# A change to a kernel

A Trainium2 kernel in raw Bass. Each change is traced through the code before it is run; then its result is given, and at the end why.

## The inputs

From the reference program:

~~~python
kernel_name = 'mk_macaron_d1_jaxref_r8_3e8491'
~~~

The reference program's inputs, by name, type and shape:

~~~text
L0_attn_x: float32 [8, 256, 256]
L0_attn_wq_idx: float32 [256, 2048]
L0_attn_wk_idx: float32 [256, 128]
L0_attn_w_iw: float32 [256, 16]
L0_attn_wq: float32 [256, 2048]
L0_attn_wk: float32 [256, 128]
L0_attn_wv: float32 [256, 128]
L0_attn_wo: float32 [2048, 256]
L0_ffn_gate_w: float32 [256, 8]
L0_ffn_w_gate: float32 [8, 256, 176]
L0_ffn_w_up: float32 [8, 256, 176]
L0_ffn_w_down: float32 [8, 176, 256]
L0_ffn_sw_gate: float32 [256, 352]
L0_ffn_sw_up: float32 [256, 352]
L0_ffn_sw_down: float32 [352, 256]
~~~

## The kernel

This version passes the check below. Parts that the changes do not touch are left out, as marked.

~~~python
import numpy as np
import concourse.bass as bass
import concourse.mybir as mybir
from collections import Counter
from contextlib import ExitStack
T = 2048
D = 256
DW = D + 2
NG = 4
GT = 512
NH = 16
NE = 8
HE = 176
NT = 39
NX = 7
BLOCK = 2432
PLACES = ([4608 + BLOCK * e for e in range(8)], [0, 2432, 4864, 8192, 10624, 13056, 16384, 18816])
ROOM = 2176
SPARE = NE * ROOM
CLEAR = 9
CLEARS = -(-(SPARE // 128 + 1) // CLEAR)
BATCHES = (((0, 1), (2, 3)), ((0, 1), (2,), (3,)))
NEG = -1e30
MARK = -3e38
SCALE = float(128) ** -0.5
EPS = 1e-5
TILES = [(b, h, 384 * b + 128 * h, 128 * (h + 1)) for b in range(2) for h in range(2)]
def order():
    def bring(*names):
        return [("bring", q) for q in names]
    def split(eh, el, *names):
        return [("split", q, eh, el) for q in names]
    def high(*names):
        return [("hi", q, "act") for q in names]
    def low(*names):
        return [("lo", q, "dve") for q in names]
    def lifts(*names):
        return [("lift", q) for q in names if q[3]]
    def centre(key, g, at, *engines):
        k = 4 // len(engines)
        return [("centre", key, g, at, eng, k * i, k) for i, eng in enumerate(engines)]
    def part(n, q):
        return ("ex", n, q // 2, q % 2)
    def scatters(n, *groups):
        return [st for r in range(2) for g in groups for st in
                [("tag", n, g)] * r + [("scatter", n, i, r) for i in range(4 * g, 4 * g + 4)]]
    def marks(n, *groups):
        return [("mark", n, g, 0) for g in groups]
    def spread(n, g, r):
        return [("scatter", n, i, r) for i in range(4 * g, 4 * g + 4)]
# ... lines 51 to 80 left out
    def prefetch(n):
        return [("fetch", n, j) for j in range(NX - 1)]
    parts = [part(0, q) for q in range(16)]
    yield from [("load", q) for q in ("x0", "x1", "gw", "ident", "iw")]
    yield from bring(("sh", 0, 0)) + [("load", "x2"), ("load", "upper"), ("load", "row"), ("load", "x3")]
    yield from bring(("sh", 0, 1), ("sh", 0, 2), *parts)
    yield ("warm", 40)
    yield from [("stats", "m0", 0, 4, 0), ("stats", "m0", 4, 4, 4), ("rough", "m0", 0, 8, 0), ("moments", "m0", 0, 8, 0)]
    yield from centre("m0", 1, 4, "dve") + centre("m0", 0, 0, "act") + [("gates",), ("stats", "m0", 8, 4, 8)]
    yield from [("flip", "m0", 1, 4, 5), ("flip", "m0", 0, 6, 7), ("logits", 0, 1, 1), ("logits", 0, 0, 3)]
    yield from [("blank", 0), ("stats", "m0", 12, 4, 12), ("unturn", 0, 1, 1), ("unturn", 0, 0, 3)]
    yield from high(*(("sh", 0, i) for i in range(3)), *parts[0:3]) + [("pick", 0, 0), ("sel", 0, 0), ("shift", 0, 0), ("warm", 12)]
    yield from [("count", 0, 0, 3), ("place", 0, 0, 3), ("choose", 0, 0)] + marks(0, 0, 1) + spread(0, 0, 0) + spread(0, 1, 0)
    yield from high(*parts[3:9]) + [("warm", 20), ("rough", "m0", 8, 8, 8), ("moments", "m0", 8, 8, 8)]
    yield from centre("m0", 3, 12, "dve") + centre("m0", 2, 8, "act")
    yield from [("flip", "m0", 3, 4, 5), ("flip", "m0", 2, 6, 7), ("logits", 0, 3, 4), ("logits", 0, 2, 5)]
    yield from [("mark", 0, 0, 1)] + spread(0, 0, 1) + low(*(("sh", 0, i) for i in range(3)))
    yield from [("unturn", 0, 3, 4), ("unturn", 0, 2, 5), ("pick", 0, 1), ("sel", 0, 1), ("shift", 0, 1), ("gu", 0, 0, 0)]
    yield from [("mark", 0, 1, 1)] + spread(0, 1, 1) + [("count", 0, 1, 6), ("place", 0, 1, 6), ("choose", 0, 1)]
    yield from marks(0, 2, 3) + scatters(0, 2, 3)
    def fill1(s, late):
        if (s, late) == (1, 0):
            yield ("tables", 0)
        elif (s, late) == (2, 0):
            yield from [("zfill", 0), ("offs", 0, 7)]
        o, p, q = (0, 0, 2, 4, 6, 8, 11, 14, 16, 16)[s:s + 3]
        if late:
            yield from low(*parts[p:min(q, 9)]) + split("act", "dve", *parts[max(p, 9):max(q, 9)])
        else:
            yield from lifts(*parts[o:p])
        if (s, late) == (7, 1):
            yield from prefetch(0)
    yield from shared(0, [0, 1], fill1, 1)
    def fill2(j):
        names = [("sm", 1)] + [("wqi", k) for k in range(4)]
        if j >= 6 and j % 4 == 2:
            i = (j - 6) // 4
            if i and i <= len(names):
                yield from split("pool", "pool", names[i - 1])
            if i < len(names):
                yield from bring(names[i])
        if j == 27:
            yield from [("read", 0, 0, r) for r in range(2)]
    yield from sparse(0, fill2)
    yield from [("sum", 0, 0, 0), ("sum", 0, 0, 1)]
    yield from [(p, "a", 0, 4, 0) for p in ("stats", "rough", "moments")] + centre("a", 0, 0, "act") + [("gain", 0, 1, 0)]
    def weigh(name):
        return bring(name) + split("pool", "pool", name)
    def fill3(s, late):
        if (s, late) == (0, 0):
            yield from bring(("sm", 0))
        elif (s, late) == (1, 0):
            yield ("flip", "a", 0, 6, 7)
        elif (s, late) == (3, 0):
            yield ("gain", 0, 1, 1)
        elif (s, late) == (4, 1):
            yield from split("pool", "pool", ("sm", 0)) + weigh(("wqi", 4))
        elif (s, late) == (5, 1):
            yield from weigh(("wqi", 5)) + [("gain", 0, 3, 0)]
    yield from shared(0, [3, 2], fill3)
    yield from [("gain", 0, 2, 0), ("gain", 0, 3, 1), ("gain", 0, 2, 1)]
    yield ("attention",)
    yield from [("project", 0, 0), ("iw", 0), ("qi", 0, 0)]
    def early(h):
        if h in (5, 9):
            yield ("stats", "a", h - 1, 4, h - 1)
        if h == 10:
            yield ("rough", "a", 4, 8, 4)
        if h == 11:
            yield ("moments", "a", 4, 8, 4)
        if h == 12:
            yield from centre("a", 1, 4, "act")
        if h == 13:
            yield ("flip", "a", 1, 3, 4)
        if h == 14:
            yield from centre("a", 2, 8, "act")
        if h in (0, 3, 6):
            yield from weigh((("wqi", 6), ("wqi", 7), ("sm", 2))[h // 3])
        if h in (9, 11, 13):
            yield from weigh(("wq", (h - 9) // 2))
        if h == 14:
            yield from weigh(("wo", 0))
    for h in range(NH):
        if h + 1 < NH:
            yield ("qi", 0, h + 1)
        yield ("l", 0, h)
        yield from early(h)
    left = []
    def begin_topk(g):
        left.extend((what, g, b, r) for b in range(2) for what, r in [("best", r) for r in range(4)] + [("mask", 0)])
        return [("causal", g, 0), ("causal", g, 1)]
    def drip(k):
        out = left[:k]
        del left[:k]
        return out
    nextq = [0]
    def ahead_to(U):
        while nextq[0] <= min(U, 63):
            yield ("q", nextq[0])
            nextq[0] += 1
    yield from begin_topk(0)
    yield from [("project", 0, 1), ("iw", 1), ("qi", 1, 0)]
    for h in range(NH):
        if h + 1 < NH:
            yield ("qi", 1, h + 1)
        yield ("l", 1, h)
        if h % 3 != 2:
            yield from drip(1)
        if h % 3 == 1:
            yield from weigh((("wq", "wo")[h // 3 % 2], (3, 1, 4, 2, 5)[h // 3]))
        if h in (2, 5, 8):
            yield (("stats", "rough", "moments")[h // 3], "a", 12, 4, 12)
        if h == 14:
            yield ("flip", "a", 2, 3, 4)
    yield from begin_topk(1)
    yield ("project", 1, 0)
    yield from ahead_to(0)
    yield from [("project", 0, 2), ("iw", 2), ("qi", 2, 0)]
    yield from ahead_to(1)
    yield from [("l", 2, 0), ("qi", 2, 1), ("l", 2, 1)]
    later = scatters(1, 0, 1)
    def prepare(U):
        stats = lambda g, i: [("stats", "m1", 4 * g + 2 * i, 2, 4 * g + 2 * i)]
        rest = lambda g, p: [(p, "m1", 4 * g, 4, 4 * g)]
        half = lambda g, i: [("half", "m1", g, i, 5)]
        first, third = [], []
        for g, begin, step in ((0, 20, 1), (1, 35, 1), (2, 51, 0)):
            chain = [stats(g, 0), stats(g, 1), rest(g, "rough"), rest(g, "moments")]
            for i, stage in enumerate(chain):
                if U == begin + (i if step else i // 2):
                    third += stage
        for g, begin in ((0, 24), (1, 39), (2, 53)):
            if U in (begin, begin + 1):
                third += centre("m1", g, 4 * g, "act", "act")[U - begin:U - begin + 1]
        for g, begin in ((0, 33), (1, 41), (2, 55)):
            if U in (begin, begin + 1):
                third += half(g, U - begin)
        if U in (43, 44):
            first.append(("logits", 1, U - 43, 5))
        elif U == 57:
            first.append(("logits", 1, 2, 5))
        if U in (44, 57):
            third.append(("pick", 1, U // 57))
        elif U in (45, 58):
            third += [("sel", 1, U // 58), ("shift", 1, U // 58)]
        elif U in (46, 59):
            third += [("count", 1, U // 59, 5), ("place", 1, U // 59, 5)]
        elif U == 47:
            third += [("choose", 1, 0)] + marks(1, 0, 1)
        elif U == 60:
            third += [("choose", 1, 1)] + marks(1, 2)
            later.extend(scatters(1, 2))
        if U == 31:
            third.append(("blank", 1))
        elif 32 <= U < 40:
            third += [("clear", k) for k in (2 * U - 64, 2 * U - 63) if k < CLEARS]
        elif U == 62:
            third += bring(*(part(1, q) for q in range(6)))
        if U >= 47:
            third += later[:2]
            del later[:2]
        for i in range(3):
            if U == 32 + i:
                third += bring(("sh", 1, i))
            elif U == 37 + 3 * i:
                third.append(("hi", ("sh", 1, i), "act"))
            elif U == 38 + 3 * i:
                third.append(("lo", ("sh", 1, i), "dve"))
        return first, third
    for U in range(64):
        g, u = divmod(U, 16)
        gi, hi = divmod(U + 34, 16)
        idx = gi < NG
        first, third = prepare(U)
        if 0 < u < 14 and idx:
            yield ("qi", gi, hi)
        elif idx and (u == 15 or U == 16):
            yield ("qi", gi, hi - 1)
        yield ("scores", U)
        yield from first
        if u == 15 and g + 1 < NG:
            yield ("project", 1, g + 1)
        if u == 14 and g < 2:
            yield ("flip", "q", g + 1, 3, 4)
        if U >= 3:
            yield ("wo", U - 3)
        if u == 1:
            if U > 1:
                yield ("pv", U - 2)
            yield ("values", g)
        if idx:
            if u == 14:
                yield from [("project", 0, gi), ("iw", gi)]
            elif u == 15:
                yield ("l", gi, 0)
            elif u == 0:
                if U:
                    yield ("l", gi, 1)
                yield ("qi", gi, 2)
            else:
                yield ("l", gi, hi)
        if 0 < u < 14 and U < 32 or u == 15 or U in (32, 33, 49):
            yield from ahead_to(U + 2 if U < 33 else U + 3)
        yield ("scale", U)
        if (U % 4 != 3 or U >= 32) and u < 13:
            yield from drip(1)
        if U >= 2 and u != 1:
            yield ("pv", U - 2)
        if U == 13:
            yield ("flip", "a", 3, 1, 2)
        if U:
            yield ("flip_p", U - 1)
        yield from ahead_to(U + 2 if U < 32 else U + 3)
        if idx and u == 0:
            yield ("l", gi, 2)
        if U < 3:
            yield from weigh(("wo", 3 + U))
        elif U < 5:
            yield from weigh(("wq", 3 + U))
        elif U < 7:
            yield from weigh(("wo", 1 + U))
        if U == 8:
            yield from centre("a", 3, 12, "act")
        if u == 10 and g < 2:
            yield from centre("q", g + 1, 4 * g + 4, "act")
        if u == 13 and g < 2:
            yield from begin_topk(g + 2)
        yield from third
    yield from [("wo", 61), ("pv", 62), ("flip_p", 63), ("wo", 62), ("pv", 63), ("wo", 63)]
    yield ("second",)
    yield from bring(*(part(1, q) for q in range(6, 16))) + later
    def fill4(s, late):
        if (s, late) == (0, 0):
            yield from [(p, "m1", 12, 4, 12) for p in ("stats", "rough", "moments")] + centre("m1", 3, 12, "dve", "act")
        elif (s, late) == (2, 0):
            yield from [("flip", "m1", 3, 6, 7)]
        elif (s, late) == (3, 0):
            yield from [("logits", 1, 3, 6), ("pick", 1, 2), ("sel", 1, 2)]
        elif (s, late) == (3, 1):
            yield ("shift", 1, 2)
        elif (s, late) == (4, 1):
            yield from [("count", 1, 2, 7), ("place", 1, 2, 7), ("choose", 1, 2)] + marks(1, 3) + scatters(1, 3)
            yield ("tables", 1)
        elif (s, late) == (6, 0):
            yield ("offs", 1, 6)
        names = [part(1, q) for q in range(16)]
        o, p, q = (0, 0, 0, 2, 4, 4, 6, 9, 12, 14, 16, 16, 16)[s:s + 3]
        if late:
            yield from split("act", "dve", *names[p:q])
        else:
            yield from lifts(*names[o:p])
        if (s, late) == (9, 1):
            yield from prefetch(1)
    yield from shared(1, [0, 1, 2], fill4)
    def fill5(j):
        if j in (25, 35):
            yield from [("read", 1, g, r) for g in ((0, 1) if j == 25 else (2,)) for r in range(2)]
        elif j == 39:
            yield ("store", 0, 0)
        if 28 <= j < NT:
            yield sums.pop(0)
    sums = [("sum", 1, g, *divmod(i, 4)) for g in range(2) for i in range(8)]
    yield from sparse(1, fill5)
    yield from [("read", 1, 3, 0), ("read", 1, 3, 1)] + sums + [("store", 1, 0), ("sum", 1, 2, 0), ("sum", 1, 2, 1), ("store", 2, 0)]
    def fill6(s, late):
        if (s, late) == (4, 0):
            yield from [("sum", 1, 3, 0), ("sum", 1, 3, 1)]
    yield from shared(1, [3], fill6)
    yield from [("store", 3, 0), ("store", 3, 1)]
def buffer(key, g):
    return {"m0": (0, 1, 2, 3), "a": (1, 1, 1, 1), "q": (4, 4, 4, 4), "m1": (1, 5, 0, 6)}[key][g]
def slot(key, g):
    return {"m0": (0, 2, 1, 3), "a": (0, 1, 1, 1), "q": (0, 0, 0, 1), "m1": (4, 5, 0, 1)}[key][g]
def turned(which, g):
    return "q" if which and g in (1, 2) else "a"
def task(st):
    n, g, i = st[1:4]
    return 3 * ((0, 1, 3, 2), (0, 1, 2, 3))[n][g] + i
def banks(st):
    kind = st[0]
    if kind == "flip":
        return st[3:5]
    if kind == "half":
        return (st[4],)
    if kind in ("logits", "unturn"):
        return (st[3],)
    if kind == "count":
        return (st[3],)
    if kind == "offs":
        return (st[2],)
    if kind == "gu":
        c = task(st)
        return (c % 2, 2 + c % 2)
    if kind in ("turn_x", "hidden", "turn_g", "sink"):
        return ({"turn_x": 0, "hidden": 2, "turn_g": 4, "sink": 6}[kind] + st[2] % 2,)
    if kind == "project":
        return ((3 if st[2] < 3 else 0, 4 if st[2] == 0 else 0)[st[1]],)
    if kind == "q":
        return (5 if st[1] < 4 else 0,)
    if kind == "qi":
        return ((0, 5)[st[2] % 2] if st[1] < 2 else 0,)
    if kind in ("l", "scores"):
        return (1, 2)
    if kind == "iw":
        return (1,)
    if kind in ("values", "flip_p"):
        return (3, 4)
    if kind == "pv":
        return (5,)
    return ()
def tally(stages):
    n, at, whole = Counter(), {}, {}
    for st in stages:
        at[st] = dict(n)
        kind = st[0]
        n[kind] += 1
        for b in banks(st):
            n["bank", b] += 1
        if kind in ("split", "hi"):
            n["hi", st[2]] += 1
        if kind in ("split", "lo"):
            n["lo", st[3 if kind == "split" else 2]] += 1
        if kind in ("flip", "half"):
            n["turned"] += 2 if kind == "flip" else 1
            n["flipped", buffer(st[1], st[2])] = n["turned"]
        if kind == "centre":
            n["xn", st[4]] += 1
            n["read", st[3]] = (n["read", st[3]] or ()) + ((st[4], n["xn", st[4]]),)
        if kind == "down" and st[3] == 2 or kind == "sum":
            n["xres"] += 2 if kind == "down" else 1
            if kind == "down":
                n["emptied", 4], n["emptied", 5] = n["xres"] - 1, n["xres"]
            whole[st[1], st[2]] = n["xres"]
        if kind == "wo" and st[1] % 16 >= 14:
            n["xres"] += 1
            n["emptied", 6 + st[1] % 2] = n["xres"]
            whole["a", st[1] // 16] = n["xres"]
    return at, whole
class Lane:
    def __init__(self, e):
        self.e, self.had = e, {}
    def wait_ge(self, sem, value):
        if value > self.had.get(sem.name, 0):
            self.e.wait_ge(sem, value)
            self.had[sem.name] = value
def macaron_kernel(nc, x, cst_in, row_in, gw_in, wsh_in, wex_in, wqi_in, ws_in, wiw_in, wq_in, wo_in, out):
# ... lines 427 to 431 left out
    ALU = mybir.AluOpType
    ACT = mybir.ActivationFunctionType
    AX = mybir.AxisListType
# ... lines 435 to 437 left out
    with ctx:
        def sb(name, shape, dt=f32, stack=ctx):
            return stack.enter_context(nc.sbuf_tensor(name, shape, dt))
        def dram(name, shape, dt=f32):
            return nc.dram_tensor(name, shape, dt, kind="Internal").ap()
        def carve(arena, o, shape):
            v = arena[:, o:o + int(np.prod(shape))]
            if len(shape) == 2:
                v = v.rearrange("p (a b) -> p a b", b=shape[1])
            elif len(shape) == 3:
                v = v.rearrange("p (a b c) -> p a b c", b=shape[1], c=shape[2])
            return v
        def f(ap):
            return ap.bitcast(f32)
        X = sb("X", [128, 16, D])
        with ExitStack() as fs:
            XN23 = sb("XN23", [128, 2, 4, DW], f32, fs)
        with ExitStack() as fs:
            RAW = sb("RAW", [128, 31232], f32, fs)
        RT = sb("RT", [128, 7168], f32r)
        RR = sb("RR", [128, 24064], f32r)
        R1 = RR[:, 0:21504]
        RAWT, RAWR = RAW[:, 0:7168], RAW[:, 7168:31232]
        stage = sb("stage", [128, 2, 768])
        xn = sb("xn", [128, 4, DW])
        xh = sb("xh", [128, 2, 2, GT], f32r)
# ... lines 464 to 467 left out
        SEL = sb("SEL", [128, 16, NE], bf16)
        TOT = sb("TOT", [128, 4, NE], bf16)
        XI = sb("XI", [128, 2, 16], u32)
        IDX = sb("IDX", [128, 8], u32)
# ... lines 472 to 474 left out
        PA = sb("PA", [128, 2816])
        ROW = sb("ROW", [128, 120])
        st6 = sb("st", [128, 16, 6])
        mv = sb("mv", [128, 16, 2])
        nt = sb("nt", [128, 16, 4])
        PS = [ctx.enter_context(nc.psum_tensor(f"ps{i}", [128, 512], f32)) for i in range(8)]
        XG = [dram(f"xg{n}", [SPARE + 128, DW]) for n in range(2)]
        YR = [dram(f"yr{n}", [2 * T + 128 * NT, D]) for n in range(2)]
        XN = carve(PA, 0, (4, DW))
        small = {}
        b = 4 * DW
        for name, shape in (("LG", (16, NE)), ("O1", (16, NE)), ("O2", (16, NE)), ("EX", (16, NE)), ("MS", (16, NE)),
                            ("T1", (16, NE)), ("T2", (16, NE)), ("m1", (16,)), ("m2", (16,)), ("k1", (16,)), ("m1x", (16,)),
                            ("ts8", (NE,)), ("CUT", (6, NE)), ("OC", (2,)), ("CF", (4, NE)), ("NUM", (3, NE)), ("BE", (3, NE)),
                            ("IB", (3, NE)), ("BS", (3, NE)), ("gw", (2, NE)), ("wiw", (2, NH)),
# ... lines 490 to 492 left out
        OFF, ROWS, CNTR = (PA[0:1, b + 40 * k:b + 40 * k + num].bitcast(i32) for k, num in enumerate((NT, NT, NE)))
        assert b + 88 <= 2816
        LG, O1, O2, EX, MS, T1, T2, m1, m2, k1, m1x, ts8, CUT, OC, CF, NUM, BE, IB, BS, gw, wiw, upper = small.values()
        less, first, wt = ROW[:, 0:64], ROW[:, 64:72], ROW[:, 72:80]
        steps, pcol, p128 = [ROW[:, 80:88], ROW[:, 88:96]], ROW[:, 96:97], ROW[:, 97:98]
        token = ROW[:, 98:114]
        class Work:
            def __init__(self, FA, RA):
                F = lambda o, *shape: carve(FA, o, shape)
                self.XF = F(1536, DW)
                self.YS = F(5 * DW, 4, D)
                o = 5 * DW + 4 * D
                self.SM, self.TM = F(o, 2, GT), F(o + 1024, 2, GT)
                self.S, self.G = F(o, 2, 176), F(o + 352, 2, 256)
                self.XS = [F(DW * k + (o + 864 - 5 * DW if k > 4 else 0), DW) for k in range(NX)]
                self.GH, self.GL = carve(RA, 0, (3, GT)), carve(RA, 1536, (3, GT))
                self.XTH, self.XTL = carve(RA, 0, (3, D)), carve(RA, 768, (3, D))
                self.GTH, self.GTL = carve(RA, 1536, (2, D)), carve(RA, 2048, (2, D))
        with ExitStack() as fs:
            M0 = Work(sb("FA1", [128, 4362], f32, fs), sb("RA1", [128, 3072], f32r, fs))
        with ExitStack() as fs:
            A = lambda name, shape, dt=f32: sb(name, shape, dt, fs)
            SP = A("SP", [128, 2, 2, 384])
            W = [PA[:, 2048:2816], A("W", [128, 768])]
            PTH = R1[:, 16384:17152].rearrange("p (h n) -> p h n", h=2)
            PTL = R1[:, 17152:17920].rearrange("p (h n) -> p h n", h=2)
            OH, OL = R1[:, 17920:18432], R1[:, 18432:18944]
            QIH = R1[:, 18944:19200].rearrange("p (b n) -> p b n", b=2)
            QIL = R1[:, 19200:19456].rearrange("p (b n) -> p b n", b=2)
            QH = R1[:, 19456:20480].rearrange("p (r b n) -> p r b n", r=4, b=2)
            QL = R1[:, 20480:21504].rearrange("p (r b n) -> p r b n", r=4, b=2)
            QF = A("QF", [128, 4, 2, 128])
            KF = A("KF", [128, 2, 128])
            KH, KL = A("KH", [128, GT], f32r), A("KL", [128, GT], f32r)
            VH, VL = A("VH", [128, 4, 128], f32r), A("VL", [128, 4, 128], f32r)
            M8 = A("M8", [128, 4, 8])
            NB, SM, RC = (A(q, [128, 2, 4]) for q in ("NB", "SM", "RC"))
            R = A("R", [128, 2, 384])
            with ExitStack() as gs:
                KIH, KIL = sb("KIH", [128, GT], f32r, gs), sb("KIL", [128, GT], f32r, gs)
                IW = sb("IW", [128, 4, NH], f32, gs)
            with ExitStack() as gs:
                K2 = sb("K2", [128, 4, DW], f32, gs)
            I, IM = PA[:, 0:768], PA[:, 768:1536]
            KIF, QIF = carve(PA, 1536, (2, 128)), carve(PA, 1792, (2, 128))
        with ExitStack() as fs:
            FA = sb("FA", [128, 4362], f32, fs)
            M1 = Work(FA, sb("RA", [128, 3072], f32r, fs))
        MOE = [M0, M1]
        BLANK = [M0.XF[:, 0:DW], stage[:, 0, 0:DW]]
        IDLE = stage[:, 1, 0:256].bitcast(bf16)
        LT = [stage[0:2 * NE, 0, 0:GT], stage[0:2 * NE, 1, 256:256 + GT]]
        SHELF = [stage[:, 0, :], stage[:, 1, :]]
        NORMED = [XN, xn, XN23[:, 0], XN23[:, 1], carve(stage[:].rearrange("p a b -> p (a b)"), 0, (4, D)),
                  K2, carve(FA, 0, (4, DW))]
        BACK = [XN[:, :, 0:D], xn[:, :, 0:D]]
        BACK += [carve(a_, o, (4, D)) for a_, o in ((RAWT, 4608), (RAWT, 5632), (RAWR, 21504), (RAWR, 22528),
                                                    (RAWR, 0), (RAWR, 1024))]
        SLOTS = [(xh[:, k], xl[:, k]) for k in range(2)]
        SLOTS += [(carve(a_, o, (2, GT)), carve(a_, o + 1024, (2, GT)))
                  for a_, o in ((RT, 2064), (RT, 4112), (RT, 4608), (RR, 21504))]
        names = ["x0", "x1", "x2", "x3", "ident", "upper", "gw", "iwl", "row", "full0", "full1", *(f"raw{i}" for i in range(19)), "hi_act", "hi_pool", "lifted",
# ... lines 555 to 559 left out
                 "vr", "vh", "vl", "iwp", "qip", "qif", "qih", "lgp", "relu", "acc", "causal", "bias", "qp", "qf", "qh",
                 "sc", "exp", "rc", "scaled", "pt", "pth", "ov", "oh", "y", "dve", "pool",
                 *(f"bank{k}" for k in range(8)), *(f"xs{k}" for k in range(NX)), *(f"yst{k}" for k in range(4)),
                 *(f"back{k}" for k in range(8)), *(f"gain{g}" for g in range(4)), *(f"out{g}" for g in range(4))]
        S = {q: ctx.enter_context(nc.semaphore(f"s_{q}")) for q in names}
        block = ctx.enter_context(nc.Block())
        def weight(name):
            what, k = name[0], name[-1]
            if what == "sm":
                return ws_in[:, 256 * k:256 * k + 256], 256, (RR[:, 23552:24064] if k == 2 else
                                                              RT[:, 6144 + 512 * k:6656 + 512 * k])
            if what == "sh":
                return wsh_in[k], 768, (RR, RT)[name[1]][:, 1536 * k:1536 * k + 1536]
            if what == "ex":
# ... lines 574 to 582 left out
        upper_of = {st[1]: (st[2], at[st].get(("hi", st[2]), 0) + 1) for st in stages if st[0] in ("split", "hi")}
        stored = {st[1]: (st[-1], at[st].get(("lo", st[-1]), 0) + 1) for st in stages if st[0] in ("split", "lo")}
        landed, held, used = {}, {}, Counter()
        for st in stages:
            if st[0] == "bring" and st[1][0] not in ("sh", "ex"):
                k = len(landed) % 2
                landed[st[1]] = (k, used[k] + 1, held.get(k))
                used[k] += 1
                held[k] = st[1]
        def hi_of(name):
            eng, value = upper_of[name]
            return S["hi_" + eng], value
        def lo_of(name):
            eng, value = stored[name]
            return S["lo_" + eng], value
        def span(m, q):
            return slice(4 * BATCHES[m][q][0], 4 * BATCHES[m][q][-1] + 4)
        def fetches(n, j):
            k = j % NX
            return n * len(range(k, NT, NX)) + j // NX + 1
        def stores(n, j):
            k = j % 4
            return n * len(range(k, NT, 4)) + j // 4 + 1
        def settled(lane, m, g):
            num = min(8 * BATCHES[m][[g in q for q in BATCHES[m]].index(True)][-1] + 8 + NE - 1, NT)
            for k in range(4):
                lane.wait_ge(S[f"yst{k}"], 16 * (m * len(range(k, NT, 4)) + len(range(k, num, 4))))
        def own(name):
            return name[2] if name[0] == "sh" else 3 + 2 * name[2] + name[3]
        def room(name, w):
            if name[0] == "sh":
                o = 1536 * name[2] + 768
                return (RAWR, RAWT)[name[1]][:, o:o + 768]
            if name[0] == "ex":
                _, n, e, p = name
                o = PLACES[n][e] + (1408 if p else 0) + w
                return RAWR[:, o:o + w]
            return SHELF[landed[name][0]][:, 0:w]
        def arrived(name):
            if name[0] in ("sh", "ex"):
                return S[f"raw{own(name)}"], 16 * (name[1] + 1)
            return S[f"full{landed[name][0]}"], 16 * landed[name][1]
        GU = [st for st in stages if st[0] == "gu"]
        TURNS = {}
        for st in stages:
            if st[0] in ("flip", "half"):
                TURNS.setdefault(st[1:3], []).extend((st, bank) for bank in banks(st))
        LOGITS = {st[1:3]: st for st in stages if st[0] == ("logits" if st[1:2] == (1,) else "unturn")}
        LAST = [[st for st in stages if st[0] == "count" and st[1] == m][-1] for m in range(2)]
        OFFS = [st for st in stages if st[0] == "offs"]
        PLACED = {(st[1], g): at[st].get("place", 0) + 1 for st in stages if st[0] == "place" for g in BATCHES[st[1]][st[2]]}
        CENTRED = {}
        for st in stages:
            if st[0] == "centre":
                CENTRED.setdefault(st[1:3], []).append((S["xn_" + st[4]], at[st].get(("xn", st[4]), 0) + 1))
        MARKED = {st[1:]: at[st].get("mark", 0) + 1 for st in stages if st[0] == "mark"}
        WEIGHED = {(st[1], g): at[st].get("choose", 0) + 1 for st in stages if st[0] == "choose"
                   for g in BATCHES[st[1]][st[2]]}
        def returned(m, g, r):
            return YR[m][T * r + 512 * g:T * r + 512 * g + 512, :].rearrange("(p t) d -> p t d", t=4)
        def drained(st, bank):
            return S[f"bank{bank}"], at[st].get(("bank", bank), 0) + 1
        def tm_done(c):
            if c < 0:
                return S["bank2"], 0
            return drained(GU[c], 2 + c % 2)
        def x_split(key, g):
            return [drained(*turn) for turn in TURNS[key, g]]
        def x_unread(key, g):
            if key == "m0":
                return S["gu"], 0
            if key == "a":
                return (S["gu"], (6, 24)[g]) if g < 2 else (S["qip"], 16 * g)
            if key == "q":
                return S["qp"], 16 * g
            return ((S["qip"], 64), (S["qip"], 64), (S["qp"], 48), (S["qp"], 64))[g]
        @block.tensor
        def _(e):
            t = Lane(e)
            regs = {}
            def three(o, pairs, first=True, last=True):
                seq = [q for lh, ll, rh, rl in pairs for q in ((lh, rh), (lh, rl), (ll, rh))]
                for i, (a, c) in enumerate(seq):
                    ins = e.matmul(o, a, c, start=first and i == 0, stop=last and i == len(seq) - 1,
                                   skip_group_check=True)
                return ins
            def plain(o, a, c, start=True, stop=True):
                return e.matmul(o, a, c, start=start, stop=stop, skip_group_check=True)
            def split_x(w, o, h, key, g):
                H, L = SLOTS[slot(key, g)]
                return [(w[:, o + 128 * dc:o + 128 * dc + 128], w[:, h + o + 128 * dc:h + o + 128 * dc + 128],
                         H[:, dc, :], L[:, dc, :]) for dc in range(2)]
            def narrow(bank, key, g, w, k):
                H, L = SLOTS[slot(key, g)]
                for i in range(4):
                    o, tok = 2 * k * i, slice(128 * i, 128 * i + 128)
                    for dc in range(2):
                        plain(PS[bank][:, o:o + 2 * k], H[:, dc, tok], w[:, dc, :], dc == 0, False)
                        ins = plain(PS[bank][:, o:o + k], L[:, dc, tok], w[:, dc, 0:k], False, dc == 1)
                return ins
            def products(bank, b, F, H, L, KXF, KXH, KXL):
                o, kb = PS[bank], slice(256 * b, 256 * b + 256)
                plain(o[:, 0:128], F[:, b, :], KXF[:, b, :])
                return three(o[:, 128:384], [(H[:, b, :], L[:, b, :], KXH[:, kb], KXL[:, kb])])
            for st in stages:
                kind, a, n = st[0], st[1:], at[st]
                def free(bank):
                    t.wait_ge(S[f"bank{bank}"], n.get(("bank", bank), 0))
                    t.wait_ge(S["xres"], n.get(("emptied", bank), 0))
                if kind in ("flip", "half"):
                    key, g = a[0:2]
                    for done in CENTRED[key, g]:
                        t.wait_ge(*done)
                    t.wait_ge(S["ident"], 16)
                    src = NORMED[buffer(key, g)]
                    for dc, bank in enumerate(a[2:4]) if kind == "flip" else [a[2:4]]:
                        free(bank)
                        for i in range(4):
# ... lines 701 to 707 left out
                elif kind == "logits" and a[0] == 0:
# ... lines 709 to 711 left out
                    H, L = SLOTS[slot("m0", g)]
# ... lines 713 to 718 left out
                elif kind == "unturn":
# ... lines 720 to 724 left out
                    ins.then_inc(S["gate"], 1)
                elif kind == "logits":
                    m, g, bank = a
                    for done in x_split(f"m{m}", g):
# ... lines 729 to 731 left out
                    narrow(bank, f"m{m}", g, gws, NE).then_inc(S["gate"], 1)
                elif kind == "count":
                    m, q, bank = a
                    groups = BATCHES[m][q]
                    o, num = 4 * groups[0], 4 * len(groups)
                    t.wait_ge(S["selected"], n.get("count", 0) + 1)
                    t.wait_ge(S["ones"], 1)
                    t.wait_ge(S["upperb"], 1)
# ... lines 740 to 753 left out
                elif kind == "gu":
# ... lines 755 to 757 left out
                    for done in x_split(f"m{m}", g):
                        t.wait_ge(*done)
                    t.wait_ge(*lo_of(("sh", m, i)))
                    for z in range(2):
                        bank = 2 * z + c % 2
                        free(bank)
                        three(PS[bank][:, :], split_x(w, 256 * z, 768, f"m{m}", g)).then_inc(S["gu"], 1)
                elif kind == "down":
# ... lines 766 to 768 left out
                    GH, GL = MOE[m].GH, MOE[m].GL
# ... lines 770 to 788 left out
                elif kind == "hidden":
# ... lines 790 to 800 left out
                    for dc in range(2):
                        H, L = (v[:, j % 3, 128 * dc:128 * dc + 128] for v in (MOE[m].XTH, MOE[m].XTL))
# ... lines 803 to 815 left out
                elif kind == "sink":
# ... lines 817 to 820 left out
                    H, L = MOE[m].GTH[:, j % 2, :], MOE[m].GTL[:, j % 2, :]
# ... lines 822 to 826 left out
                elif kind == "project":
# ... lines 828 to 833 left out
                    H, L = SLOTS[slot(key, g)]
# ... lines 835 to 863 left out
                elif kind in ("qi", "q"):
# ... lines 865 to 868 left out
                    for done in x_split(key, g):
                        t.wait_ge(*done)
                    t.wait_ge(*lo_of(("wqi" if kind == "qi" else "wq", h // 2)))
                    free(bank)
                    three(PS[bank][:, :], split_x(w, o, 512, key, g)).then_inc(S["qip" if kind == "qi" else "qp"], 1)
                elif kind == "l":
                    g, h = a
# ... lines 876 to 878 left out
                    t.wait_ge(S["qif"], 16 * g + h + 1)
                    t.wait_ge(*drained(("qi", g, h), bank))
                    F, H, L = (QF[:, h % 4], QH[:, h % 4], QL[:, h % 4]) if g < 2 else (QIF, QIH, QIL)
                    for b in range(2):
                        free(1 + b)
                        products(1 + b, b, F, H, L, KIF, KIH, KIL).then_inc(S["lgp"], 1)
                elif kind == "scores":
                    U = a[0]
# ... lines 887 to 896 left out
                elif kind == "flip_p":
                    U = a[0]
# ... lines 899 to 906 left out
                elif kind == "pv":
                    U = a[0]
# ... lines 909 to 919 left out
                elif kind == "wo":
                    U = a[0]
                    g, u = divmod(U, 16)
                    j, b = divmod(u, 2)
                    bank = 6 + b
                    t.wait_ge(*drained(("pv", U), 5))
                    if j == 0:
                        free(bank)
# ... lines 928 to 941 left out
        def _(e):
            t = Lane(e)
            def copy(o, i):
                return e.activation(o, i, ACT.Copy)
            for st in stages:
# ... lines 947 to 953 left out
                elif kind == "logits" and a[0] == 0:
                    m, g, bank = a
                    t.wait_ge(S["turnable"], n.get("logits", 0) + 1)
                    t.wait_ge(S["gate"], n.get("unturn", 0))
                    copy(LT[g % 2], PS[bank][0:2 * NE, :]).then_inc(S[f"bank{bank}"], 1)
# ... lines 959 to 963 left out
                elif kind == "centre" and a[3] == "act":
                    key, g, o, _, from_, num = a
                    t.wait_ge(S["rstd"], n["moments"])
                    t.wait_ge(S["xt"], n.get(("flipped", buffer(key, g)), 0))
                    if key == "a":
                        t.wait_ge(S["sct1"], 128)
                    elif key == "q":
                        t.wait_ge(S["lo_pool"], n[("lo", "pool")])
                    elif (key, g) == ("m1", 1):
                        t.wait_ge(S["lgp"], 128)
# ... lines 974 to 993 left out
                elif kind == "shift":
                    r = span(*a)
                    t.wait_ge(S["shifted"], n.get("shift", 0) + 1)
                    e.activation(EX[:, r, :], EX[:, r, :], ACT.Exp).then_inc(S["expd"], 1)
                    e.activation(m2[:, r], m2[:, r], ACT.Exp).then_inc(S["raised"], 1)
# ... lines 999 to 1047 left out
                elif kind == "project":
                    which, g = a
                    c = n.get("project", 0)
                    XF, XH = ((KIF, KIH), (KF, KH))[which]
# ... lines 1052 to 1066 left out
                elif kind in ("qi", "q"):
                    if kind == "qi":
# ... lines 1069 to 1071 left out
                        if g < 2:
                            F, H = QF[:, h % 4], QH[:, h % 4]
                            t.wait_ge(S["lgp"], 2 * (c - 3))
                        else:
                            F, H = QIF, QIH
                            t.wait_ge(S["lgp"], 2 * c)
                    else:
                        c = a[0]
                        h = c % 16
                        F, H = QF[:, h % 4], QH[:, h % 4]
# ... lines 1082 to 1084 left out
                    p2 = PS[banks(st)[0]][:, :].rearrange("p (b z n) -> p b z n", b=2, z=2)
                    copy(F, p2[:, :, 0, :]).then_inc(S["qif" if kind == "qi" else "qf"], 1)
                    copy(H, p2[:, :, 1, :]).then_inc(S["qih" if kind == "qi" else "qh"], 1)
                elif kind == "l":
                    c = n.get("l", 0)
                    for b in range(2):
                        t.wait_ge(S["lgp"], 2 * c + b + 1)
                        t.wait_ge(S["acc"], 4 * c - 2 + 2 * b)
                        if b == 0:
                            t.wait_ge(S["vl"], 2 * n.get("values", 0))
                        e.activation(R[:, b, :], PS[1 + b][:, 0:384], ACT.Relu).then_inc(S[f"bank{1 + b}"], 1)
                elif kind == "scores":
                    U = a[0]
# ... lines 1098 to 1106 left out
                elif kind == "flip_p":
                    U = a[0]
# ... lines 1109 to 1112 left out
                elif kind == "pv":
                    U = a[0]
# ... lines 1115 to 1118 left out
        def _(e):
# ... lines 1120 to 1122 left out
            def then(ins):
                own[0] += 1
                ins.then_inc(S["dve"], 1)
                return own[0]
            def after(value):
                t.wait_ge(S["dve"], value)
            def tt(o, p, q, alu):
                return e.tensor_tensor(o, p, q, alu)
            def ts(o, i, p, q, o1, o2=ALU.bypass):
                return e.tensor_scalar(o, i, p, q, o1, o2) if q is not None else e.tensor_scalar(o, i, p, None, o1)
            for st in stages:
                kind, a, n = st[0], st[1:], at[st]
                def x_ready(key, g):
                    if key == "m0":
                        t.wait_ge(S[f"x{g}"], 16)
                    elif key == "a" and g:
                        t.wait_ge(S[f"gain{g}"], 32)
                    else:
                        t.wait_ge(S["xres"], whole[0 if key == "a" else "a", g])
# ... lines 1142 to 1192 left out
                elif kind == "centre" and a[3] == "dve":
                    key, g, o, _, from_, num = a
                    t.wait_ge(S["rstd"], n["moments"])
                    t.wait_ge(S["xt"], n.get(("flipped", buffer(key, g)), 0))
                    if key == "a":
# ... lines 1198 to 1209 left out
                elif kind in ("flip", "half"):
                    key, g = a[0:2]
                    H, L = SLOTS[slot(key, g)]
# ... lines 1213 to 1215 left out
                elif kind == "unturn" or kind == "logits" and a[0] == 1:
                    m, g, bank = a
                    t.wait_ge(S["gate"], n.get("logits", 0) + 1 if m else n.get("unturn", 0) + 1)
                    if m:
                        t.wait_ge(S["lgp"], 128)
                        t.wait_ge(S["bias"], 16)
                        t.wait_ge(S["weights"], 2)
                    two = PS[bank][:, 0:64].rearrange("p (t k e) -> p t k e", k=2, e=NE)
                    t.wait_ge(S["dve"], own[0])
                    c = then(e.tensor_copy(LG[:, 4 * g:4 * g + 4, :], two[:, :, 0, :]))
                    after(c)
# ... lines 1227 to 1262 left out
                elif kind == "place":
# ... lines 1264 to 1268 left out
                    ps = PS[bank]
                    t.wait_ge(S["cnt"], n.get("place", 0) + 1)
                    if m:
                        for g in range(4):
# ... lines 1273 to 1281 left out
                    ins.then_inc(S[f"bank{bank}"], 1)
                    t.wait_ge(*drained(("count",) + a, bank))
                    c1 = then(tt(T1[:, r, :], MS[:, r, :], O1[:, r, :], ALU.mult))
                    c2 = then(tt(T2[:, r, :], MS[:, r, :], O2[:, r, :], ALU.mult))
# ... lines 1286 to 1293 left out
                elif kind == "tables":
# ... lines 1295 to 1298 left out
                    flat = lambda v: v.rearrange("p k e -> p (k e)")
                    t.wait_ge(S["xi"], n["place"])
                    then(e.memset(CF[:, 0, :], 0.0))
                    c = then(ts(cut, cut, 7, None, ALU.logical_shift_right))
# ... lines 1303 to 1337 left out
                elif kind == "shift":
# ... lines 1339 to 1343 left out
                    after(c)
                    tt(EX[:, r, :], LG[:, r, :], across(m1), ALU.subtract).then_inc(S["shifted"], 1)
                elif kind == "choose":
                    m = a[0]
                    r = span(*a)
                    after(own[0])
                    t.wait_ge(S["xi"], n["place"])
                    if m:
                        for g in range(4):
                            t.wait_ge(S[f"sct{g}"], 128)
                    t.wait_ge(S["expd"], n.get("choose", 0) + 1)
                    c = then(e.tensor_reduce(k1[:, r], EX[:, r, :], AX.X, ALU.add))
                    after(c)
# ... lines 1357 to 1359 left out
                    after(c)
                    t.wait_ge(S["raised"], n.get("choose", 0) + 1)
                    tt(W2[:, 1, r], W2[:, 0, r], m2[:, r], ALU.mult).then_inc(S["weights"], 1)
                elif kind == "mark":
# ... lines 1364 to 1447 left out
                elif kind == "project":
                    which, g = a
                    c = n.get("project", 0)
                    XH, XL = ((KIH, KIL), (KH, KL))[which]
# ... lines 1452 to 1454 left out
                elif kind == "values":
                    c = n.get("values", 0)
                    for z in range(2):
# ... lines 1458 to 1461 left out
                        t.wait_ge(S[f"bank{3 + z}"], n.get(("bank", 3 + z), 0) + 1)
                        t.wait_ge(S["ov"], n.get("pv", 0))
                        e.tensor_copy(VH[:, 2 * z:2 * z + 2, :], rv).then_inc(S["vh"], 1)
                        t.wait_ge(S["vh"], 2 * c + z + 1)
# ... lines 1466 to 1474 left out
                elif kind in ("qi", "q"):
                    if kind == "qi":
                        g, h = a
                        H, L = (QH[:, h % 4], QL[:, h % 4]) if g < 2 else (QIH, QIL)
                        t.wait_ge(S["qih"], 16 * g + h + 1)
                    else:
                        H, L = QH[:, a[0] % 4], QL[:, a[0] % 4]
# ... lines 1482 to 1528 left out
                elif kind == "scores":
                    U = a[0]
# ... lines 1531 to 1544 left out
                elif kind == "scale":
                    U = a[0]
# ... lines 1547 to 1550 left out
                elif kind == "flip_p":
                    U = a[0]
# ... lines 1553 to 1556 left out
                elif kind == "pv":
                    U = a[0]
                    t.wait_ge(S["oh"], U + 1)
                    tt(OL, PS[5][:, :], f(OH), ALU.subtract).then_inc(S["bank5"], 1)
                elif kind == "wo" and a[0] % 16 >= 14:
                    U = a[0]
# ... lines 1563 to 1569 left out
        def _(e):
            t = Lane(e)
            own = [0]
            def then(ins):
                own[0] += 1
                ins.then_inc(S["pool"], 1)
                t.wait_ge(S["pool"], own[0])
            for st in stages:
                kind, a, n = st[0], st[1:], at[st]
                if kind == "warm" and not n.get("warm", 0):
                    e.memset(stage[:, 1, 0:256], 1.0).then_inc(S["warm"], 1)
                elif kind == "split":
                    name, eh, el = a
# ... lines 1583 to 1650 left out
                elif kind == "scale":
                    U = a[0]
# ... lines 1653 to 1661 left out
        def _(e):
# ... lines 1663 to 1672 left out
            for st in stages:
# ... lines 1674 to 1677 left out
                elif kind == "bring":
                    name = a[0]
                    src, w, _ = weight(name)
                    if name[0] in ("sh", "ex"):
                        if name[1]:
                            t.wait_ge(*((S["qip"], 64) if name[0] == "sh" else (S["qp"], 64) if name[2] < 3 else (S["y"], 64)))
                    elif landed[name][2]:
                        t.wait_ge(*lo_of(landed[name][2]))
# ... lines 1686 to 1740 left out
def kernel(**inputs):
# ... lines 1742 to 1746 left out
    def halves(w):
        return w.reshape(2, 128, w.shape[1]).transpose(1, 0, 2)
    def shared(w):
        w = _np.concatenate([w, _np.zeros((D, 32), w.dtype)], axis=1)
        return halves(w).reshape(128, 2, 3, 128).transpose(2, 0, 1, 3).reshape(3, 128, 256)
    down = _np.concatenate([a["ffn_sw_down"], _np.zeros((32, D), a["ffn_sw_down"].dtype)], axis=0).reshape(3, 128, D)
    wsh = _np.concatenate([shared(a["ffn_sw_gate"]), shared(a["ffn_sw_up"]), down], axis=2)
    def by_pairs(w):
        return halves(w).reshape(128, 2, 8, 2, 128).transpose(2, 0, 3, 1, 4).reshape(8, 128, 512)
# ... lines 1756 to 1782 left out
    for name in arrays:
        arrays[name] = _np.ascontiguousarray(arrays[name])
        args.append(nc.dram_tensor(name, arrays[name].shape, _mybir.dt.from_np(arrays[name].dtype),
                                   kind="ExternalInput").ap())
    args.append(nc.dram_tensor("out_0", (T, D), _mybir.dt.float32, kind="ExternalOutput").ap())
# ... lines 1788 to 1791 left out
~~~

## The check

Each version is built for the chip and then run in the instruction-level simulator with its race detector on. The run must end, and the outputs must be finite and agree with the reference within bounds. A version can fail by a data race, a semaphore race, a deadlock, NaN or inf, wrong values, a read of memory that it has not written, or a refusal by the build. The simulator fills memory that was never written with NaN and refuses most reads of bytes that still belong to an earlier tile.

## Change 1, to the kernel above

~~~diff
--- before.py
+++ after.py
@@ -197,97 +197,103 @@
     yield from ahead_to(0)
     yield from [("project", 0, 2), ("iw", 2), ("qi", 2, 0)]
     yield from ahead_to(1)
-    yield from [("l", 2, 0), ("qi", 2, 1), ("l", 2, 1)]
+    yield from [("l", 2, 0), ("qi", 2, 1)]
     later = scatters(1, 0, 1)
     def prepare(U):
         stats = lambda g, i: [("stats", "m1", 4 * g + 2 * i, 2, 4 * g + 2 * i)]
         rest = lambda g, p: [(p, "m1", 4 * g, 4, 4 * g)]
-        half = lambda g, i: [("half", "m1", g, i, 5)]
-        first, third = [], []
-        for g, begin, step in ((0, 20, 1), (1, 35, 1), (2, 51, 0)):
-            chain = [stats(g, 0), stats(g, 1), rest(g, "rough"), rest(g, "moments")]
-            for i, stage in enumerate(chain):
-                if U == begin + (i if step else i // 2):
-                    third += stage
-        for g, begin in ((0, 24), (1, 39), (2, 53)):
+        half = lambda g, i: [("half", "m1", g, i, 1 + i)]
+        first, second, third = [], [], []
+        for i, U0 in enumerate((20, 21, 35, 37, 51, 52)):
+            if U == U0:
+                first += stats(i // 2, i % 2)
+        for i, U0 in enumerate((22, 39, 52)):
+            if U == U0:
+                first += rest(i, "rough")
+        for i, U0 in enumerate((23, 41, 53)):
+            if U == U0:
+                first += rest(i, "moments")
+        for g, begin in ((0, 24), (1, 42), (2, 53)):
             if U in (begin, begin + 1):
                 third += centre("m1", g, 4 * g, "act", "act")[U - begin:U - begin + 1]
-        for g, begin in ((0, 33), (1, 41), (2, 55)):
-            if U in (begin, begin + 1):
-                third += half(g, U - begin)
-        if U in (43, 44):
-            first.append(("logits", 1, U - 43, 5))
-        elif U == 57:
-            first.append(("logits", 1, 2, 5))
-        if U in (44, 57):
-            third.append(("pick", 1, U // 57))
-        elif U in (45, 58):
-            third += [("sel", 1, U // 58), ("shift", 1, U // 58)]
-        elif U in (46, 59):
-            third += [("count", 1, U // 59, 5), ("place", 1, U // 59, 5)]
-        elif U == 47:
-            third += [("choose", 1, 0)] + marks(1, 0, 1)
-        elif U == 60:
-            third += [("choose", 1, 1)] + marks(1, 2)
-            later.extend(scatters(1, 2))
+        for i, U0 in enumerate((33, 34, 44, 45, 55, 55)):
+            if U == U0:
+                second += half(i // 2, i % 2)
+        for g, U0 in enumerate((46, 46, 56)):
+            if U == U0:
+                first.append(("logits", 1, g, 0 if g == 1 else 5))
+        for q, begin in ((0, 47), (1, 57)):
+            if U == begin:
+                first.append(("pick", 1, q))
+            elif U == begin + 1:
+                first.append(("sel", 1, q))
+            elif U == begin + 2:
+                first += [("shift", 1, q), ("count", 1, q, 5), ("place", 1, q, 5)]
+            elif U == begin + 3:
+                first += [("choose", 1, q)] + (marks(1, 2) if q else marks(1, 0, 1))
+                if q:
+                    later.extend(scatters(1, 2))
         if U == 31:
             third.append(("blank", 1))
         elif 32 <= U < 40:
             third += [("clear", k) for k in (2 * U - 64, 2 * U - 63) if k < CLEARS]
         elif U == 62:
             third += bring(*(part(1, q) for q in range(6)))
-        if U >= 47:
+        if U >= 50:
             third += later[:2]
             del later[:2]
         for i in range(3):
             if U == 32 + i:
                 third += bring(("sh", 1, i))
-            elif U == 37 + 3 * i:
+            elif U == (50, 52, 58)[i]:
                 third.append(("hi", ("sh", 1, i), "act"))
-            elif U == 38 + 3 * i:
-                third.append(("lo", ("sh", 1, i), "dve"))
-        return first, third
+            elif U == (54, 56, 61)[i]:
+                first.append(("lo", ("sh", 1, i), "dve"))
+        return first, second, third
     for U in range(64):
         g, u = divmod(U, 16)
         gi, hi = divmod(U + 34, 16)
         idx = gi < NG
-        first, third = prepare(U)
+        first, second, third = prepare(U)
         if 0 < u < 14 and idx:
             yield ("qi", gi, hi)
         elif idx and (u == 15 or U == 16):
             yield ("qi", gi, hi - 1)
         yield ("scores", U)
+        if U >= 32 and not first:
+            yield from drip(1)
         yield from first
         if u == 15 and g + 1 < NG:
             yield ("project", 1, g + 1)
         if u == 14 and g < 2:
             yield ("flip", "q", g + 1, 3, 4)
+        if U == 13:
+            yield ("flip", "a", 3, 3, 4)
         if U >= 3:
             yield ("wo", U - 3)
-        if u == 1:
-            if U > 1:
-                yield ("pv", U - 2)
-            yield ("values", g)
+        if u == 1 and U > 1:
+            yield from [("pv", U - 2), ("values", g)]
+        if U == 0:
+            yield from ahead_to(2)
         if idx:
             if u == 14:
                 yield from [("project", 0, gi), ("iw", gi)]
             elif u == 15:
                 yield ("l", gi, 0)
             elif u == 0:
-                if U:
-                    yield ("l", gi, 1)
-                yield ("qi", gi, 2)
+                yield from [("l", gi, 1), ("qi", gi, 2)]
             else:
                 yield ("l", gi, hi)
         if 0 < u < 14 and U < 32 or u == 15 or U in (32, 33, 49):
             yield from ahead_to(U + 2 if U < 33 else U + 3)
         yield ("scale", U)
-        if (U % 4 != 3 or U >= 32) and u < 13:
+        if U < 32 and u < 13 and u != 1 and (u == 3 or u % 4 != 3):
             yield from drip(1)
+        if U == 0:
+            yield ("values", 0)
         if U >= 2 and u != 1:
             yield ("pv", U - 2)
-        if U == 13:
-            yield ("flip", "a", 3, 1, 2)
+        yield from second
         if U:
             yield ("flip_p", U - 1)
         yield from ahead_to(U + 2 if U < 32 else U + 3)
@@ -374,11 +380,11 @@
     if kind in ("turn_x", "hidden", "turn_g", "sink"):
         return ({"turn_x": 0, "hidden": 2, "turn_g": 4, "sink": 6}[kind] + st[2] % 2,)
     if kind == "project":
-        return ((3 if st[2] < 3 else 0, 4 if st[2] == 0 else 0)[st[1]],)
+        return ((3 if st[2] < 3 else 0, 0 if st[2] < 2 else 5)[st[1]],)
     if kind == "q":
-        return (5 if st[1] < 4 else 0,)
+        return (5 if st[1] < 3 else 0,)
     if kind == "qi":
-        return ((0, 5)[st[2] % 2] if st[1] < 2 else 0,)
+        return ((0, 5)[st[2] % 2] if st[1] < 2 else 0 if st[2] == 2 or st[1:] in ((2, 0), (2, 1)) else 5,)
     if kind in ("l", "scores"):
         return (1, 2)
     if kind == "iw":
~~~

### Trace

1. The hunks, in order.
 - Before the loop, `("l",2,1)` is removed.
 - In `prepare`, `half` moves from bank 5 to banks 1 and 2 (`1 + i`). Stats, rough, moments, logits, pick, sel, shift, count, place and choose get new times. Scatters start at U=50. `hi`/`lo` of the second shared weights move later. A list `second` is added.
 - In the loop, drips from U=32 run only when `first` is empty. `flip a 3` uses banks 3 and 4. `ahead_to(2)` comes earlier within U=0, and `values 0` moves to U=0. `l(gi,1)` is unconditional at u=0.
 - In `banks`, `project(1,g)` goes to 0 or 5, `q` 3 goes to bank 0, and most `qi` of groups 2 and 3 go to bank 5.

2. Is every `l` still present, once, in order? At U=0, `divmod(34,16)` is (2,2), so the stages are `l(2,1)`, `qi(2,2)`, then `l(2,2)`. At U=13 `qi(2,15)` and `l(2,15)` come. U=15 gives `qi(3,0)`, `l(3,0)`. U=16 gives `qi(3,1)`, `l(3,1)`, `qi(3,2)`, `l(3,2)`. U=29 gives `qi(3,15)`, `l(3,15)`. That makes 64 of each, so `lgp` reaches 128.

3. Can the single QIF buffer block? The Scalar side waits `lgp >= 2*c`. For `qi(2,2)`, c=34, so 68 is needed; `l(2,1)` brings it and precedes it on TensorE. For `qi(2,1)`, 66 comes from `l(2,0)`. For `qi(3,2)`, c=50 needs 100, met by `l(3,1)`. No stage waits on a later one.

4. Bank 5 now holds q 0..2, `project(1,2)`, `project(1,3)`, `qi`, `pv`, logits and count. Each printed TensorE branch calls `free(bank)`, which waits for every earlier use counted by `tally`. At U=13 `qi(2,15)` waits for `pv 10`, drained in the U=12 stages. `l` waits `drained(("qi", g, h), bank)`; its bank comes from lines left out (876-878). The printed Scalar `qi` branch takes `banks(st)[0]`. Two writers cannot overlap the drain between them.

5. Does the second `half` bank clash with `l` or `scores`? The tuple is ("half","m1",g,i,1+i), and `banks` returns `st[4]`, that is 1 or 2; TensorE iterates over `[a[2:4]]` = (i, bank). The stages are U=33, 34, 44, 45, 55, 55, after `scores U` and before `scores U+1`. `free` orders the write after the last reader, and the next `scores` counts the `half` use. The last `l` is at U=29, so only scores share these banks. The drains of `half` and `scores` are left out.

6. The slots of `half`: group 0 writes slot 4 and group 1 slot 5, guarded by (`qip`,64), reached at U=29. Group 2 writes slot 0, guarded by (`qp`,48); q 47 is issued by U=44 through `ahead_to(U+3)`. No cycle exists.

7. The chain of the second norm. Group 0 has stats 20, 21, rough 22, moments 23, centre 24, 25, half 33, 34. Group 1 has 35, 37, 39, 41, centre 42, 43, half 44, 45. Group 2 has stats 51, then stats and rough at 52 in that order; moments is in `first` of 53 and centre in `third` of 53 and 54; half is at 55. Residual inputs: `wo 31` is emitted at U=34 and `wo 47` at U=50, both before their stats, which also wait on `xres`. K2 aliases KIH, and `centre` for ("m1",1) waits `lgp` 128.

8. Do the top-k items still finish? `begin_topk` adds 10. For U=0..12 the drips fall at u=0, 2, 3, 4, 5, 6, 8, 9, 10, 12: ten. The same holds for 16..28. From 32, `first` is filled at 35, 37, 39 and 41, so the drips are 32, 33, 34, 36, 38, 40, 42, 43, 44, 45: ten again, the last mask at 45. Scores of group 3 begin at 48.

9. LG starts at PA column 1032, inside IM (768:1536). Could the logits overwrite a live IM, or hang? The Vector branch for m=1 waits `S["lgp"],128` and `S["bias"],16`. The masks finish at U=45, logits come at U=46, so the wait is satisfiable with one stage to spare and protects IM. The small arrays from LG to CUT end at 1032+896+64+8+48 = 2048, exactly where W[0] begins, so pick through choose at 47..50 do not touch W.

10. Routing order: logits 0 and 1 at U=46 use banks 5 and 0, and `gate` values 5 and 6 come from one in-order engine. Pick 47, sel 48, shift/count/place 49, choose and marks 50, scatters from 50. Count at U=49 takes bank 5 after `pv 46`; `pv 47` waits until place frees it. Batch 1: logits 56, pick 57, sel 58, count 59, choose 60. The first scatters hold 18 entries, gone by U=58; of the 9 added at 60, 8 go by 63 and one is emitted by `+ later`.

11. `flip a 3` at U=13 writes slot 1. The guard is `qip >= 48`, and `qi(2,15)` is yielded at the top of U=13, ahead of it. Its banks 3 and 4 are next used by `flip_p 12`, which follows. `project(0,3)` at U=14 comes after.

12. `values 0` at U=0 comes before `pv 0` at U=2, and x slot 0 stays until `flip q 1` at U=14. The Scalar `l(2,2)` then waits `vl >= 2`; Vector meets `values 0` earlier in its stream, so this closes. The scratch waits of `values` on the Scalar side are left out. `ahead_to(2)` only needs ring entry 2 of 4.

13. Shared weights: bring 32..34, `hi` 50, 52, 58, `lo` 54, 56, 61, each `hi` before its `lo`, and both before `shared(1)`. Counters are computed from the list, so the new order keeps them consistent.

14. Nothing in the printed lines fails. The riskiest new access is the LG write at U=46 over IM, closed by `t.wait_ge(S["bias"], 16)` with the last mask at U=45; next is `half` in banks 1 and 2, closed by `free(bank)`. The remaining doubt lies in unseen drain lines that might fix a bank number. The forecast is a pass.

Verdict before the run: it passes the check (chance of passing: 80 in 100).

### Result

The version passed the check. It also gave the right result on a Trainium2 chip.

## Why change 1 passed

A near version deadlocked:

~~~text
DeadlockException: Deadlock detected!
simulate(): machine quiescent with 52 timeline(s) still parked — deadlock:
  core 0 I-12632: parked on SemWait { wait: SyncWait { sync_type: semaphore, id: 203, ant_name: Some("s_ov"), wait_mode: sem_ge_imm, wait_value: Some(35), wait_reg: None }, receive_overhead_ns: 4 }
  core 0 I-16368: parked on SemWait { wait: SyncWait { sync_type: semaphore, id: 193, ant_name: Some("s_bias"), wait_mode: sem_ge_imm, wait_value: Some(16), wait_reg: None }, receive_overhead_ns: 11 }
[cut]
~~~

From that version to this one:

~~~diff
--- before.py
+++ after.py
@@ -220,7 +220,7 @@
             if U == U0:
                 second += half(i // 2, i % 2)
-        for g, U0 in enumerate((36, 46, 56)):
+        for g, U0 in enumerate((46, 46, 56)):
             if U == U0:
-                first.append(("logits", 1, g, 5))
+                first.append(("logits", 1, g, 0 if g == 1 else 5))
         for q, begin in ((0, 47), (1, 57)):
             if U == begin:
@@ -229,8 +229,6 @@
                 first.append(("sel", 1, q))
             elif U == begin + 2:
-                first += [("shift", 1, q), ("count", 1, q, 5)]
+                first += [("shift", 1, q), ("count", 1, q, 5), ("place", 1, q, 5)]
             elif U == begin + 3:
-                first.append(("place", 1, q, 5))
-            elif U == begin + 4:
                 first += [("choose", 1, q)] + (marks(1, 2) if q else marks(1, 0, 1))
                 if q:
@@ -242,5 +240,5 @@
         elif U == 62:
             third += bring(*(part(1, q) for q in range(6)))
-        if U >= 51:
+        if U >= 50:
             third += later[:2]
             del later[:2]
@@ -248,7 +246,7 @@
             if U == 32 + i:
                 third += bring(("sh", 1, i))
-            elif U == (46, 50, 52)[i]:
+            elif U == (50, 52, 58)[i]:
                 third.append(("hi", ("sh", 1, i), "act"))
-            elif U == (49, 54, 56)[i]:
+            elif U == (54, 56, 61)[i]:
                 first.append(("lo", ("sh", 1, i), "dve"))
         return first, second, third
@@ -263,5 +261,5 @@
             yield ("qi", gi, hi - 1)
         yield ("scores", U)
-        if U >= 32 and (not first or U == 36):
+        if U >= 32 and not first:
             yield from drip(1)
         yield from first
~~~

The place most likely to break is the pair of second-router logits. Before copying into `LG`, the Vector branch runs `t.wait_ge(S["bias"], 16)`. The group 3 top-k stages must come earlier in the stage list, or this wait cannot be met. In the passing version the ten items queued at U=29 drip at 32, 33, 34, 36, 38, 40, 42, 43, 44 and 45. `enumerate((46, 46, 56))` puts both logits after the last mask, so the same wait also protects `IM`, which `LG` overlaps.

The near version had `enumerate((36, 46, 56))`. At U=36 only four of the ten items had been emitted, and both masks were still ahead. Its message shows a timeline parked on `s_bias` with value 16. The other parked wait, `s_ov` with value 35, stands for `pv 34`, which is emitted at U=36 after those logits and also uses bank 5. Likely TensorE is held there because Vector never drains the bank.

The rule comes from the code and the message: an in-order stream must not wait for increments that depend on its own later stages. The `mask` lines that raise `bias` are left out. Group 1 logits use bank 0, so the two logits at U=46 need not share bank 5.

The trace in hindsight. The forecast was right. Steps 8 and 9 decided it: ten drips from U=32 recount to a last one at 45, and the logits at 46 then meet `S["bias"],16`. The near run confirms that this placement matters.



Step 4's ordering for `project`, `pv`, logits and count rests on left-out lines, since their `free(bank)` calls are not printed. Step 5's drains of `half` and `scores`, and step 9's claim that pick through choose stay off `W`, rest on them too. The check and the chip run give no sign of trouble in the moved banks 1 and 2, in the bank 5 handover, or in the Scalar side of `values 0`.

To carry over. When a stage whose engine waits on a fixed semaphore total is moved earlier in a shared stage list, count the producing stages emitted before it. If the last producer comes later in the same in-order streams, the wait becomes a deadlock.
